# Layer norms, attention and two passes of top-two expert routing

A Trainium2 kernel in raw Bass, and a series of changes to it. Each change is traced through the code, then its result is given.

The kernel runs 64 tiles of 128 rows in eight groups through a top-two expert block, attention and a second expert block, with a layer norm in front of each. `stage_order` fixes at build time one list `STEPS` of transposes (`T`), matmuls (`M`), norms (`N`), attention units and gates; the tensor and scalar engines both follow it. The gpsimd queue scatters normed rows into expert order in DRAM and gathers results back, the sync queue loads and stores the expert blocks, and the vector engine does statistics, gating, attention arithmetic and combines. Small rings hold the data in flight: `T` and `xg` of `NT` and `NX`, `eo` of `NE`, `qk` and `v` of `RING` tiles, and pairs of PSUM banks. Counting semaphores order the engines, with wait values computed from positions such as `T_AT`, `M_AT` and `X_AT`.

## The inputs

The reference program's inputs, by name, type and shape:

~~~text
L0_attn_x: float32 [4, 2048, 256]
L0_attn_Wp: float32 [256, 256]
L0_attn_bp: float32 [256]
L0_attn_Wq: float32 [256, 256]
L0_attn_bq: float32 [256]
L0_attn_Wk: float32 [256, 256]
L0_attn_bk: float32 [256]
L0_attn_Wv: float32 [256, 256]
L0_attn_bv: float32 [256]
L0_attn_Wo: float32 [256, 256]
L0_attn_bo: float32 [256]
L0_ffn_We: float32 [8, 256, 256]
L0_ffn_be: float32 [8, 256]
L0_ffn_Wg: float32 [256, 8]
L0_ffn_bg: float32 [8]
~~~

## The kernel

This version passes the check below. Parts that the changes do not touch are left out, as marked.

~~~python
import concourse.bass as bass
from concourse import mybir
from contextlib import ExitStack
INPUTS = ["L0_attn_x", "L0_attn_Wp", "L0_attn_bp", "L0_attn_Wq", "L0_attn_bq", "L0_attn_Wk", "L0_attn_bk",
          "L0_attn_Wv", "L0_attn_bv", "L0_attn_Wo", "L0_attn_bo", "L0_ffn_We", "L0_ffn_be", "L0_ffn_Wg", "L0_ffn_bg"]
B, S, D, H, E = 4, 2048, 256, 16, 8
DH = D // H
PART = 128
TILES = B * S // PART
ROWS = S // TILES
KB = D // PART
BANK = 512
EPS = 1e-5
FFN1, FFN2 = 0, 1
LN1, LN2, LN3 = range(3)
LN_OF_FFN = (LN1, LN3)
SIZES = (8,) * 8
NG = len(SIZES)
FIRST = [[sum(SIZES[:g]) for g in range(NG)]]
COUNT = [list(SIZES)]
FIRST.append([max(1, a - 1) for a in FIRST[0]])
COUNT.append([(FIRST[1][g + 1] if g + 1 < NG else TILES + 1) - FIRST[1][g] for g in range(NG)])
MOST = max(COUNT[0] + COUNT[1])
def block_count(f, g):
    return 2 * COUNT[f][g] + E - 1
def x_units(f, g):
    return (block_count(f, g) + 1) // 2
PITCH = 2 * max(x_units(f, g) for f in range(2) for g in range(NG))
PAIRS = TILES // 2
def pairs_of(f, g):
    a = (FIRST[f][g] - f) // 2
    return range(a, a + COUNT[f][g] // 2)
UNITS, UNITS_OF = [], []
# ... lines 34 to 41 left out
EARLY = [len(m) // 2 for m in UNITS_OF]
GATE_OPS = 35
LN_OPS = 13
ATTN_OPS = 16
COMB_OPS = 4
def slot(tile):
    return tile % TILES
def stage_order():
    order = []
    for s in range(-2, NG + 2):
        items = []
        def place(units, lo, hi):
            for i, u in enumerate(units):
                items.append((lo + (hi - lo) * i / max(len(units) - 1, 1), u))
        if 0 <= s - 2 < NG:
            place([("X", FFN2, s - 2, i) for i in range(x_units(FFN2, s - 2))], 0.00, 0.36)
        if 0 <= s - 1 < NG:
            h = s - 1
            place([("S", u) for u in UNITS_OF[h][EARLY[h]:]], 0.07, 0.24)
            pairs, early = pairs_of(FFN2, h), sum(UNITS[u][1] for u in UNITS_OF[h][:EARLY[h]]) // 2
            place([("O", P) for P in pairs[:early]], 0.03, 0.14)
            place([("O", P) for P in pairs[early:]], 0.25, 0.37)
            place([("A", FFN2, P) for P in pairs_of(FFN2, h)], 0.53, 0.61)
            place([("R", FFN2, h)], 0.68, 0.68)
            place([("G", FFN2, h)], 0.66, 0.66)
        if 0 <= s < NG:
            place([("B", P) for P in pairs_of(FFN1, s)], 0.43, 0.66)
            place([("S", u) for u in UNITS_OF[s][:EARLY[s]]], 0.78, 0.90)
        if 0 <= s + 1 < NG:
            place([("X", FFN1, s + 1, i) for i in range(x_units(FFN1, s + 1))], 0.39 if s >= 1 else 0.0, 0.99 if s >= 1 else 0.44)
        if 0 <= s + 2 < NG:
            first = -0.9 if s < 0 else 0.0
            place([("A", FFN1, P) for P in pairs_of(FFN1, s + 2)], 0.74 + first, 0.82 + first)
            place([("G", FFN1, s + 2)], 0.87 + first, 0.87 + first)
            place([("R", FFN1, s + 2)], 0.89 + first, 0.89 + first)
        if s == -2:
# ... lines 78 to 83 left out
    for i, u in enumerate(flat):
        if u[0] not in "AOBX":
            if held and u[0] == "R":
                steps.append(("M", held))
                held = None
            steps.append((u[0], u))
            continue
        if held and not (u[0] == "X" or held[0] == "X" or u[0] == held[0] != "O"):
            steps.append(("M", held))
            held = None
        steps.append(("T", u))
        if held:
            steps.append(("M", held))
        held = u
    steps.append(("M", held))
    with_norms, ts = [], [k for k, st in enumerate(steps) if st[0] == "T"]
    at = {}
    for n, k in enumerate(ts):
        if steps[k][1][0] in "AB":
            k0 = ts[max(n - 2, 0)]
            k0 = max([k0] + [i + 1 for i in range(k0, k) if steps[i][0] in "RW" or
                             (steps[k][1][0] == "B" and steps[i][0] == "M" and
                              steps[i][1][:2] == ("X", FFN1) and steps[k][1][1] in pairs_of(FFN1, steps[i][1][2])) or
                             (steps[k][1][:2] == ("A", FFN2) and steps[i][0] == "T" and steps[i][1][0] == "O")])
            at.setdefault(k0, []).append(steps[k][1])
    for k, st in enumerate(steps):
        for u in at.get(k, ()):
            with_norms.append(("N", u))
        with_norms.append(st)
    return with_norms
STEPS = stage_order()
T_AT = {u: n for n, u in enumerate(u for what, u in STEPS if what == "T")}
M_AT = {u: n for n, u in enumerate(u for what, u in STEPS if what == "M")}
X_ORDER = [u for what, u in STEPS if what == "T" and u[0] == "X"]
X_AT = {u: n for n, u in enumerate(X_ORDER)}
assert [u for what, u in STEPS if what == "M"] == [u for what, u in STEPS if what == "T"]
S_AT = {u[1]: n for n, u in enumerate(u for what, u in STEPS if what == "S")}
assert all(S_AT[u] == u for u in S_AT)
R_ORDER = [(u[1], u[2]) for what, u in STEPS if what == "R"]
SMALL_BEFORE = dict(zip(R_ORDER, [None] + R_ORDER))
assert [u[1:] for what, u in STEPS if what == "M" and u[0] == "A"] == [(f, P) for f, g in R_ORDER for P in pairs_of(f, g)]
GATHER_ORDER = []
# ... lines 126 to 130 left out
GATHER_AT = {fp: n for n, fp in enumerate(GATHER_ORDER)}
NT, NX, NE, NGB, RING = 3, 3, 3, 3, 10
LN2_HALVES = [(g, h) for g in range(NG) for h in range(2)]
NORMED_OF = {(f, g): FFN2 if (f, g) == (FFN1, 1) else f for f in range(2) for g in range(NG)}
NORMED_BEFORE = {(FFN1, 2): (FFN1, 0), (FFN2, 0): (FFN1, 1)}
NORMED_BEFORE.update({(f, g): (f, g - 1) for f in range(2) for g in range(1, NG) if (f, g) not in ((FFN1, 1), (FFN1, 2))})
def tiles_before(f, g, parity=None):
    return sum(COUNT[f][i] for i in range(g) if parity is None or i % 2 == parity)
def build(nc, x, Wp, bp, Wq, bq, Wk, bk, Wv, bv, Wo, bo, We, be, Wg, bg, out):
    f32, bf16, u32, i32 = mybir.dt.float32, mybir.dt.bfloat16, mybir.dt.uint32, mybir.dt.int32
    ACT, ALU, AX = mybir.ActivationFunctionType, mybir.AluOpType, mybir.AxisListType
    with ExitStack() as ctx:
        def sb(name, shape, dt=f32):
            return ctx.enter_context(nc.sbuf_tensor(name, shape, dt))
        def pb(name):
            return ctx.enter_context(nc.psum_tensor(name, [PART, BANK], f32))
        def sem(name):
            return ctx.enter_context(nc.semaphore(name))
        def dram(name, shape, dt=f32):
            return nc.dram_tensor(name, shape, dt).ap()
# ... lines 151 to 164 left out
        T = [sb(f"T{c}", [PART, 2, KB, PART]) for c in range(NT)]
# ... lines 166 to 241 left out
        def x_blocks(u):
            _, f, g, i = u
            return 2 * i, min(2, block_count(f, g) - 2 * i)
        def group_of(f, P):
            return next(g for g in range(NG) if P in pairs_of(f, g))
        def rows_of(there, f, g):
            return there[f][g % 2][0:PART * block_count(f, g), :]
        def block_rows(there, f, g):
            return rows_of(there, f, g).rearrange("(p n) d -> p n d", n=block_count(f, g))
        def gate_value(f, g, k):
            return GATE_OPS * g + k
        @block.sync
        def _(sp):
            def first_loads():
                sp.dma_start(be_raw[:], be.rearrange("e (c n) -> (e c) n", n=16)).then_inc(be_loaded, 16)
                sp.dma_start(wg[:], Wg.rearrange("(k p) e -> p k e", p=PART)).then_inc(small_loaded, 16)
                for w, W in enumerate((Wq, Wk, Wv, Wo, Wp)):
                    sp.dma_start(w_raw[:, w, :, :], W.rearrange("(k p) n -> p k n", p=PART)).then_inc(
                        w_loaded if w < 4 else wp_loaded, 16)
                for k in range(KB):
                    sp.dma_start(we[:, k, :].rearrange("p (e n) -> p e n", e=E),
                                 We[:, k * PART:(k + 1) * PART, :].rearrange("e p n -> p e n")).then_inc(we_loaded, 16)
                for q in range(2, TILES // 4):
                    sp.dma_start(res[:, 4 * q:4 * q + 4, :], x_tiles[:, 4 * q:4 * q + 4, :]).then_inc(x_loaded[q], 16)
# ... lines 266 to 279 left out
            def load_step(j):
                u = X_ORDER[j]
                _, f, g, i = u
                b0, nb = x_blocks(u)
                if i == 0:
                    sp.wait_ge(scattered[f][g % 2], 32 * (tiles_before(f, g, g % 2) + COUNT[f][g]))
                if j >= NX:
                    sp.wait_ge(tr_done, T_AT[X_ORDER[j - NX]] + 1)
                sp.dma_start(xg[j % NX][:, 0:nb, :], block_rows(xs, f, g)[:, b0:b0 + nb, :]
                             ).then_inc(xg_loaded[j % NX], 16)
            def store_step(j):
                u = X_ORDER[j]
                _, f, g, i = u
                b0, nb = x_blocks(u)
                sp.wait_ge(block_copied, j + 1)
                if i == 0 and g >= 2:
                    sp.wait_ge(comb_ops[f], COMB_OPS * pairs_of(f, g - 2).stop)
                sp.dma_start(block_rows(ys, f, g)[:, b0:b0 + nb, :], eo[j % NE][:, 0:nb, :]
                             ).then_inc(eo_stored[j % NE], 16)
            def out_step(P):
                sp.wait_ge(comb_ops[FFN2], COMB_OPS * (P + 1))
                if P < PAIRS - 1:
                    sp.dma_start(out_tiles[:, 2 * P + 1:2 * P + 3, :], res[:, 2 * P + 1:2 * P + 3, :]).then_inc(y_stored, 16)
                else:
                    sp.dma_start(out_tiles[:, TILES - 1, :], res[:, TILES - 1, :]).then_inc(y_stored, 16)
                    for b in range(B):
                        sp.dma_start(out_rows[b, 1:ROWS, 0, :], res[ROWS * b:ROWS * (b + 1) - 1, 0, :]).then_inc(y_stored, 16)
                    sp.dma_start(out_rows[:, 0, 0, :], res[ROWS - 1:PART:ROWS, 0, :]).then_inc(y_stored, 16)
            def wrap_out_step():
                sp.wait_ge(mix_copied, 3)
                sp.wait_ge(normed_done[LN2], 1)
                for there, here in ((wrap_qk, qk[:, 0:2].rearrange("p t w n -> p t (w n)")), (wrap_v, v[:, 0:2]), (wrap_x1, res[:, 0])):
                    for b in range(B):
                        sp.dma_start(there[ROWS * b:ROWS * (b + 1) - 1], here[ROWS * b + 1:ROWS * (b + 1)]).then_inc(wrap_stored, 16)
                        sp.dma_start(there[ROWS * (b + 1) - 1:ROWS * (b + 1)], here[ROWS * b:ROWS * b + 1]).then_inc(wrap_stored, 16)
            def wrap_in_step():
                sp.wait_ge(wrap_stored, 16 * 6 * B)
                sp.wait_ge(attn_ops, ATTN_OPS * (len(UNITS) - 2))
                c = TILES % RING
                sp.dma_start(qk[:, c:c + 2].rearrange("p t w n -> p t (w n)"), wrap_qk).then_inc(wrap_loaded, 16)
                sp.dma_start(v[:, c:c + 2], wrap_v).then_inc(wrap_loaded, 16)
                sp.dma_start(res[:, 0], wrap_x1).then_inc(wrap_loaded, 16)
            def loaded_by(j):
                ahead = min(j + NX, len(X_ORDER))
                while X_ORDER[ahead - 1][1:3] != X_ORDER[j][1:3] and X_ORDER[ahead - 1][1] == X_ORDER[j][1] == FFN2:
                    ahead -= 1
                return ahead
            asked = 0
            for j, u in enumerate(X_ORDER):
                _, f, g, i = u
                if f == FFN1 and i == 0 and g == 2:
                    wrap_out_step()
                if f == FFN2 and i == 0 and g >= 1:
                    for P in pairs_of(FFN2, g - 1):
                        out_step(P)
                if f == FFN2 and i == 0 and g == NG - 2:
                    wrap_in_step()
                while asked < loaded_by(j):
                    load_step(asked)
                    asked += 1
                store_step(j)
            for P in pairs_of(FFN2, NG - 1):
                out_step(P)
            sp.wait_ge(y_stored, 16 * (PAIRS - 1 + 1 + B + 1))
        @block.gpsimd
        def _(pool):
            nc.gpsimd.memset(ident[:], 0.0).then_inc(ident_set, 1)
            pool.wait_ge(ident_set, 1)
            nc.gpsimd.affine_select(out=ident[:], in_=ident[:], compare_op=ALU.not_equal, fill=1.0, base=0,
                                    pattern=[[-1, PART]], channel_multiplier=1).then_inc(ident_set, 1)
            nc.gpsimd.iota(count_up[:], pattern=[[1, 32]], base=0, channel_multiplier=0).then_inc(tables_set, 1)
            nc.gpsimd.memset(one_row[:], 1.0)
            nc.gpsimd.memset(idle[:], 0.0)
            nc.gpsimd.memset(normed2[:, 0], 0.0)
            nc.gpsimd.memset(ones[:], 1.0).then_inc(zeros_set, 1)
            pool.wait_ge(zeros_set, 1)
            nc.gpsimd.affine_select(out=below[:], in_=ones[:], compare_op=ALU.is_gt, fill=0.0, base=0,
                                    pattern=[[1, PART]], channel_multiplier=-1).then_inc(tables_set, 1)
            nc.gpsimd.memset(be_rows[:], 0.0).then_inc(zeros_set, 1)
            pool.dma_start(bg_all[:], bg.partition_broadcast(PART)).then_inc(bias_loaded, 16)
            for k in range(KB):
# ... lines 361 to 365 left out
            def scatter_step(f, g):
                n = COUNT[f][g]
                pool.wait_ge(gate_ops[f], gate_value(f, g, 29))
                behind = 2 if f == FFN1 else 1
                if g < behind:
                    pool.wait_ge(xs_zeroed[g if f == FFN1 else 2], 16)
                else:
                    pool.wait_ge(tr_done, T_AT[("X", f, g - behind, x_units(f, g - behind) - 1)] + 1)
                for t in range(n):
                    for k in range(2):
                        at = k * n + t
                        nc.gpsimd.indirect_dma_start(
                            out=rows_of(xs, f, g), out_offset=bass.IndirectOffsetOnAxis(ap=rows[f][g % 2][:, at:at + 1], axis=0),
                            in_=normed[NORMED_OF[f, g]][:, t, :], in_offset=None).then_inc(scattered[f][g % 2], 16)
            def gather_step(f, g):
                n = COUNT[f][g]
                last = X_AT[("X", f, g, x_units(f, g) - 1)]
                for j in range(last - NE + 1, last + 1):
                    pool.wait_ge(eo_stored[j % NE], 16 * (j // NE + 1))
                for i, P in enumerate(pairs_of(f, g)):
                    r = GATHER_AT[f, P]
                    if r >= NGB:
                        fb, Pb = GATHER_ORDER[r - NGB]
                        pool.wait_ge(comb_ops[fb], COMB_OPS * (Pb + 1))
                    for t in range(2):
                        for k in range(2):
                            at = k * n + 2 * i + t
                            nc.gpsimd.indirect_dma_start(
                                out=gathered_rows[r % NGB][:, k, t, :], out_offset=None, in_=rows_of(ys, f, g),
                                in_offset=bass.IndirectOffsetOnAxis(ap=rows[f][g % 2][:, at:at + 1], axis=0)
                            ).then_inc(gathered[r % NGB], 16)
# ... lines 397 to 406 left out
        def _(pe):
            pe.wait_ge(ident_set, 2)
            def transpose_step(u):
                n, kind = T_AT[u], u[0]
                bank = tr_bank[n % 2]
                if kind == "A":
                    f, P = u[1:]
                    g = group_of(f, P)
                    pe.wait_ge(normed_done[LN_OF_FFN[f]], 2 * (P + 1))
                    t0 = 2 * P + f - FIRST[f][g]
                    source = [normed[NORMED_OF[f, g]][:, t0 + t, :] for t in range(2)]
# ... lines 418 to 429 left out
                if n >= 2:
                    pe.wait_ge(tr_copied, n - 1)
                for t, rows_ in enumerate(source):
                    for k in range(KB):
# ... lines 434 to 437 left out
            def experts_step(f, g, i):
                b0, nb = 2 * i, min(8, block_count(f, g) - 2 * i)
                pe.wait_ge(gate_ops[f], gate_value(f, g, 35))
                _, values = nc.values_load_multi_w_load_instructions(
                    expert_at[f][g % 2][0:1, b0:b0 + nb], engines=(mybir.EngineType.PE,), min_val=0, max_val=(E - 1) * D,
                    skip_runtime_bounds_check_because="the table is the least of the count and E - 1, times D")
                for b in range(nb):
                    expert_reg[b0 + b] = values[b]
            def block_step(u):
                _, f, g, i = u
                j = X_AT[u]
                if i % 4 == 0:
                    experts_step(f, g, i)
                pe.wait_ge(tr_copied, T_AT[u] + 1)
                if j >= 2:
                    pe.wait_ge(block_copied, j - 1)
                b0, nb = x_blocks(u)
                xT, bank = T[T_AT[u] % NT], block_bank[j % 2]
# ... lines 456 to 461 left out
                                            start=False, stop=True)
                last.then_inc(m_done, 1)
            def logits_step(u):
                _, f, P = u
                g = group_of(f, P)
                pe.wait_ge(tr_copied, T_AT[u] + 1)
                if P == pairs_of(f, g).start and SMALL_BEFORE[f, g]:
                    fb, gb = SMALL_BEFORE[f, g]
                    pe.wait_ge(gate_ops[fb], gate_value(fb, gb, 16))
                nT = T[T_AT[u] % NT]
                for t in range(2):
                    c = f * MOST * E + (2 * P + f - FIRST[f][g] + t) * E
                    for k in range(KB):
                        last = nc.tensor.matmul(small_bank[:, c:c + E], nT[:, t, k, :], wg[:, k, :],
                                                start=(k == 0), stop=(k == KB - 1))
                last.then_inc(m_done, 1)
            def qkv_step(u):
                P = u[1]
                pe.wait_ge(tr_copied, T_AT[u] + 1)
                nT = T[T_AT[u] % NT]
                for m in range(3):
                    r = 3 * P + m
                    if r >= 2:
                        pe.wait_ge(mix_copied, r - 1)
                    bank = mix_bank[r % 2]
                    if m < 2:
# ... lines 488 to 496 left out
            def projection_step(u):
                P = u[1]
                pe.wait_ge(tr_copied, T_AT[u] + 1)
                if P >= 1:
                    pe.wait_ge(x2_done, P)
                aT = T[T_AT[u] % NT]
                for t in range(2):
                    for k in range(KB):
                        nc.tensor.matmul(proj_bank[:, t * D:(t + 1) * D], aT[:, t, k, :], wo[:, k, :], start=(k == 0), stop=False)
                    last = nc.tensor.matmul(proj_bank[:, t * D:(t + 1) * D], ones[:], bias_rows[:, 2 * D:3 * D], start=False, stop=True)
                last.then_inc(m_done, 1)
            def prefix_step(f, g):
                n = COUNT[f][g]
                pe.wait_ge(gate_ops[f], gate_value(f, g, 13))
                c = 2 * MOST * E * (1 + f)
                nc.tensor.matmul(small_bank[:, c:c + n * E], below[:], mask[f][:, 0:n * E], start=True, stop=True)
                nc.tensor.matmul(small_bank[:, c + n * E:c + 2 * n * E], ones[:], mask[f][:, 0:n * E],
                                 start=True, stop=True).then_inc(prefix_done[f], 1)
# ... lines 515 to 557 left out
            for what, u in STEPS:
# ... lines 559 to 562 left out
                elif what == "R":
                    if u == ("R", FFN1, 0):
                        pe.wait_ge(zeros_set, 1)
                        pe.wait_ge(tables_set, 2)
                    prefix_step(u[1], u[2])
                elif what == "M" and u[0] == "X":
                    if not blocks_waited:
                        pe.wait_ge(we_loaded, 16 * KB)
                        pe.wait_ge(be_rows_loaded, 16)
                        blocks_waited = True
                    block_step(u)
                elif what == "M" and u[0] == "A":
                    if not small_waited:
                        pe.wait_ge(small_loaded, 16)
                        small_waited = True
                    logits_step(u)
                elif what == "M" and u[0] == "B":
                    if not qkv_waited:
                        pe.wait_ge(bias_ops, 8)
                        qkv_waited = True
                    qkv_step(u)
# ... lines 584 to 586 left out
        def _(act):
            def normalise_step(u):
                if u[0] == "B":
                    P = u[1]
                    g = group_of(FFN1, P)
                    first = pairs_of(FFN1, g).start
                    half = 2 * g + (P - first >= (len(pairs_of(FFN1, g)) + 1) // 2)
                    act.wait_ge(ln_ops[LN2], LN_OPS * (half + 1))
                    if P == 0:
                        for zeroed in xs_zeroed:
                            act.wait_ge(zeroed, 16)
                    if P >= 2:
                        act.wait_ge(tr_done, T_AT[("B", P - 2)] + 1)
                    for t in range(2):
                        at = 2 * (P - first) + t
                        nc.scalar.activation(normed2[:, P % 2, t, :], res[:, slot(2 * P + t), :], ACT.Identity,
                                             scale=rstd[:, LN2, at:at + 1], bias=shift[:, LN2, at:at + 1]).then_inc(normed_done[LN2], 1)
                    return
                _, f, P = u
                g, ln = group_of(f, P), LN_OF_FFN[f]
                act.wait_ge(ln_ops[ln], LN_OPS * (g + 1))
                if P == pairs_of(f, g).start and (f, g) in NORMED_BEFORE:
                    fb, gb = NORMED_BEFORE[f, g]
                    act.wait_ge(scattered[fb][gb % 2], 32 * (tiles_before(fb, gb, gb % 2) + COUNT[fb][gb]))
                for t in range(2):
                    at = 2 * P + f + t - FIRST[f][g]
                    nc.scalar.activation(normed[NORMED_OF[f, g]][:, at, :], res[:, slot(2 * P + f + t), :], ACT.Identity,
                                         scale=rstd[:, ln, at:at + 1], bias=shift[:, ln, at:at + 1]).then_inc(normed_done[ln], 1)
            def copy_step(u):
                n = T_AT[u]
                act.wait_ge(tr_done, n + 1)
                if n >= NT:
                    act.wait_ge(m_done, n - NT + 1)
                nt = x_blocks(u)[1] if u[0] == "X" else 2
                nc.scalar.copy(T[n % NT][:, 0:nt].rearrange("p t k n -> p (t k n)"), tr_bank[n % 2][:, 0:nt * D]).then_inc(tr_copied, 1)
            def block_out_step(u):
                j = X_AT[u]
                nb = x_blocks(u)[1]
                act.wait_ge(m_done, M_AT[u] + 1)
                if j >= NE:
                    act.wait_ge(eo_stored[j % NE], 16 * (j // NE))
                nc.scalar.copy(eo[j % NE][:, 0:nb].rearrange("p t n -> p (t n)"), block_bank[j % 2][:, 0:nb * D]).then_inc(block_copied, 1)
            def qkv_out_step(u):
                P = u[1]
                if 2 * P >= RING:
                    needed = 2 * P + 1 - (RING - 1)
                    done = next(w for w, (a, m) in enumerate(UNITS) if a <= needed < a + m) + 1
                    act.wait_ge(attn_ops, ATTN_OPS * done)
                if 2 * P == RING:
                    act.wait_ge(wrap_stored, 16 * 6 * B)
                for m in range(2):
                    act.wait_ge(qk_done, 2 * P + m + 1)
                    nc.scalar.copy(qk[:, (2 * P + m) % RING].rearrange("p w n -> p (w n)"), mix_bank[(3 * P + m) % 2][:, :]).then_inc(mix_copied, 1)
                act.wait_ge(m_done, M_AT[u] + 1)
                c = (2 * P) % RING
                nc.scalar.copy(v[:, c:c + 2].rearrange("p t n -> p (t n)"), mix_bank[(3 * P + 2) % 2][:, :]).then_inc(mix_copied, 1)
            def second_step(f, g):
                n = COUNT[f][g]
                act.wait_ge(gate_ops[f], gate_value(f, g, 14))
                nc.scalar.activation(second[f][:, 0:n], margin[f][:, 0:n], ACT.Exp).then_inc(second_done[f], 1)
            def exp_step(w):
                n = UNITS[w][1]
                act.wait_ge(attn_ops, ATTN_OPS * w + 7)
                nc.scalar.activation(prob[:, :, 0:n * H], score[:, :, 0:n * H], ACT.Exp, scale=DH ** -0.5).then_inc(exp_done, 1)
            def setup_step(stage):
                if stage == 1:
                    act.wait_ge(setup_pe, 1)
                    for k in range(KB):
                        nc.scalar.copy(wT_qk[:, k, :], mix_bank[k][:, :]).then_inc(setup_act, 1)
                    nc.scalar.copy(wT_v, block_bank[0][:, :].rearrange("p (k n) -> p k n", k=KB)).then_inc(setup_act, 1)
                    nc.scalar.copy(wo[:], proj_bank[:, :].rearrange("p (k n) -> p k n", k=KB)).then_inc(setup_act, 1)
                elif stage == 2:
                    act.wait_ge(setup_pe, 2)
                    for k in range(KB):
                        nc.scalar.copy(wqkv[:, k, 0:2 * D], mix_bank[k][:, :]).then_inc(setup_act, 1)
                    nc.scalar.copy(wqkv[:, :, 2 * D:3 * D], block_bank[0][:, :].rearrange("p (k n) -> p k n", k=KB)).then_inc(setup_act, 1)
                elif stage == 4:
                    act.wait_ge(setup_pe, 4)
                    nc.scalar.copy(bv_wide, mix_bank[0][:, 0:KB * PART].rearrange("p (k n) -> p k n", k=KB)).then_inc(setup_act, 1)
            for what, u in STEPS:
                if what == "W":
# ... lines 668 to 681 left out
        def _(dve):
            def await_apart(s, value):
                dve.wait_ge(s, value)
                nc.vector.tensor_copy(idle[:, 0:1], idle[:, 1:2])
            def stats_step(ln, tile, at, n_before):
                nc.vector.bn_stats(stats[:, ln, at], res[:, slot(tile), :]).then_inc(stat_done[ln], 1)
# ... lines 688 to 690 left out
                def after(k):
                    dve.wait_ge(done, base + k)
# ... lines 693 to 718 left out
            def ln1_step(g):
                for t in range(COUNT[FFN1][g]):
                    tile = FIRST[FFN1][g] + t
                    if tile % 4 == 0 or t == 0:
                        dve.wait_ge(x_loaded[tile // 4], 16)
                    stats_step(LN1, tile, t, tile)
                rstd_step(LN1, g, 0, COUNT[FFN1][g], FIRST[FFN1][g])
            def gate_step(f, g):
                ops, n = gate_ops[f], COUNT[f][g]
                def after(k):
                    dve.wait_ge(ops, gate_value(f, g, k))
                def wide(ap):
                    return ap.unsqueeze(2).to_broadcast([PART, n, E])
# ... lines 732 to 735 left out
                nc.vector.tensor_tensor(L, small_bank[:, c:c + n * E].rearrange("p (t e) -> p t e", e=E),
                                        bg_all[:].unsqueeze(1).to_broadcast([PART, n, E]), ALU.add).then_inc(ops, 1)
                after(1)
                nc.vector.tensor_reduce(top[:, 0, 0:n], L, AX.X, ALU.max).then_inc(ops, 1)
                after(2)
                nc.vector.tensor_tensor(is_top[:, 0, 0:n], L, wide(top[:, 0, 0:n]), ALU.is_equal).then_inc(ops, 1)
                after(3)
                nc.vector.tensor_tensor(rank_top[:, 0, 0:n], is_top[:, 0, 0:n], rank, ALU.mult).then_inc(ops, 1)
                after(4)
                nc.vector.tensor_reduce(top_rank[:, 0, 0:n], rank_top[:, 0, 0:n], AX.X, ALU.min).then_inc(ops, 1)
                after(5)
                nc.vector.tensor_tensor(hot[f][:, 0, 0:n], rank_top[:, 0, 0:n], wide(top_rank[:, 0, 0:n]), ALU.is_equal).then_inc(ops, 1)
                after(6)
                nc.vector.scalar_tensor_tensor(out=L2, in0=hot[f][:, 0, 0:n], scalar=-3e38, in1=L, op0=ALU.mult, op1=ALU.add).then_inc(ops, 1)
                after(7)
                nc.vector.tensor_reduce(top[:, 1, 0:n], L2, AX.X, ALU.max).then_inc(ops, 1)
                after(8)
                nc.vector.tensor_tensor(is_top[:, 1, 0:n], L2, wide(top[:, 1, 0:n]), ALU.is_equal).then_inc(ops, 1)
                after(9)
                nc.vector.tensor_tensor(rank_top[:, 1, 0:n], is_top[:, 1, 0:n], rank, ALU.mult).then_inc(ops, 1)
                after(10)
                nc.vector.tensor_reduce(top_rank[:, 1, 0:n], rank_top[:, 1, 0:n], AX.X, ALU.min).then_inc(ops, 1)
                after(11)
                nc.vector.tensor_tensor(hot[f][:, 1, 0:n], rank_top[:, 1, 0:n], wide(top_rank[:, 1, 0:n]), ALU.is_equal).then_inc(ops, 1)
                after(12)
                nc.vector.tensor_tensor(mask[f][:, 0:n * E].rearrange("p (e t) -> p t e", e=E), hot[f][:, 0, 0:n], hot[f][:, 1, 0:n],
                                        ALU.add).then_inc(ops, 1)
                nc.vector.tensor_tensor(margin[f][:, 0:n], top[:, 1, 0:n], top[:, 0, 0:n], ALU.subtract).then_inc(ops, 1)
            def sort_step(f, g):
                ops, n, par, nb = gate_ops[f], COUNT[f][g], g % 2, block_count(f, g)
                m = n * E
                def after(k):
                    dve.wait_ge(ops, gate_value(f, g, k))
                c = 2 * MOST * E * (1 + f)
                dve.wait_ge(prefix_done[f], g + 1)
                nc.vector.tensor_tensor_scan(before[:, 1:1 + m], one_row[:, 0:m], small_bank[:, c + m:c + 2 * m], 0.0,
                                             ALU.mult, ALU.add).then_inc(ops, 1)
                after(15)
                nc.vector.tensor_tensor(place_[:, 0:m], small_bank[:, c:c + m], before[:, 0:m], ALU.add).then_inc(ops, 1)
                nc.vector.tensor_tensor(expert_count[:], before[:, n:m + 1:n], before[:, 0:m:n], ALU.subtract).then_inc(ops, 1)
                after(17)
                nc.vector.tensor_tensor(reached[:, :, 0:n], expert_count[:].unsqueeze(2).to_broadcast([PART, E, n]),
                                        full_blocks[:, 0:n].unsqueeze(1).to_broadcast([PART, E, n]), ALU.is_gt).then_inc(ops, 1)
                after(18)
                nc.vector.tensor_reduce(blocks_of[:], reached[:, :, 0:n], AX.X, ALU.add).then_inc(ops, 1)
                after(19)
                nc.vector.tensor_tensor_scan(block_end[:, 1:1 + E], one_row[:, 0:E], blocks_of[:], 0.0, ALU.mult, ALU.add).then_inc(ops, 1)
                after(20)
                nc.vector.scalar_tensor_tensor(out=offset[:], in0=block_end[:, 0:E], scalar=float(PART), in1=before[:, 0:m:n],
                                               op0=ALU.mult, op1=ALU.subtract).then_inc(ops, 1)
                after(21)
                nc.vector.tensor_tensor(place_[:, 0:m].rearrange("p (e t) -> p e t", e=E), place_[:, 0:m].rearrange("p (e t) -> p e t", e=E),
                                        offset[:].unsqueeze(2).to_broadcast([PART, E, n]), ALU.add).then_inc(ops, 1)
                after(22)
                for k in range(2):
                    nc.vector.tensor_tensor(placed[:, k, 0:n], hot[f][:, k, 0:n], place_[:, 0:m].rearrange("p (e t) -> p t e", e=E),
                                            ALU.mult).then_inc(ops, 1)
                after(24)
                nc.vector.tensor_reduce(position[:, 0:2 * n].rearrange("p (k t) -> p k t", k=2), placed[:, :, 0:n], AX.X, ALU.add).then_inc(ops, 1)
                after(25)
                nc.vector.tensor_copy(position_int[:, 0:2 * n], position[:, 0:2 * n]).then_inc(ops, 1)
# ... lines 797 to 800 left out
                nc.vector.tensor_scalar(out=block_back[:, 0:2 * n], in0=block_no[:, 0:2 * n], scalar1=float(1 - PART * nb), scalar2=None,
                                        op0=ALU.mult).then_inc(ops, 1)
                after(28)
                if g >= 2:
                    dve.wait_ge(comb_ops[f], COMB_OPS * pairs_of(f, g - 2).stop)
                nc.vector.scalar_tensor_tensor(out=rows[f][par][:, 0:2 * n], in0=position[:, 0:2 * n], scalar=float(nb),
                                               in1=block_back[:, 0:2 * n], op0=ALU.mult, op1=ALU.add).then_inc(ops, 1)
                dve.wait_ge(second_done[f], g + 1)
                nc.vector.tensor_scalar(out=twice[f][:, 0:n], in0=second[f][:, 0:n], scalar1=1.0, scalar2=2.0,
                                        op0=ALU.add, op1=ALU.mult).then_inc(ops, 1)
                after(30)
                nc.vector.reciprocal(share[f][par][:, 0, 0:n], twice[f][:, 0:n]).then_inc(ops, 1)
                after(31)
                nc.vector.tensor_tensor(share[f][par][:, 1, 0:n], share[f][par][:, 0, 0:n], second[f][:, 0:n], ALU.mult).then_inc(ops, 1)
                nc.vector.tensor_tensor(ended[:, 0:nb], numbers[0:1, 0:nb].unsqueeze(2).to_broadcast([1, nb, E]),
                                        block_end[0:1, 1:1 + E].unsqueeze(1).to_broadcast([1, nb, E]), ALU.is_ge).then_inc(ops, 1)
                after(33)
                nc.vector.tensor_reduce(ended_count[:, 0:nb], ended[:, 0:nb], AX.X, ALU.add).then_inc(ops, 1)
                after(34)
                nc.vector.tensor_scalar(out=expert_at[f][par][:, 0:nb], in0=ended_count[:, 0:nb], scalar1=float(E - 1), scalar2=float(D),
                                        op0=ALU.min, op1=ALU.mult).then_inc(ops, 1)
            def combine_step(f, P):
                r, g = GATHER_AT[f, P], group_of(f, P)
                done, base = comb_ops[f], COMB_OPS * P
                at = 2 * P + f - FIRST[f][g]
                dve.wait_ge(gathered[r % NGB], 64 * (r // NGB + 1))
                for k in range(2):
                    for t in range(2):
                        if k == 1:
                            dve.wait_ge(done, base + 1 + t)
                        row = res[:, slot(2 * P + f + t), :]
                        nc.vector.scalar_tensor_tensor(out=row, in0=gathered_rows[r % NGB][:, k, t, :], scalar=share[f][g % 2][:, k, at + t:at + t + 1],
                                                       in1=row, op0=ALU.mult, op1=ALU.add).then_inc(done, 1)
            def combine1_step(g, half):
                pairs = pairs_of(FFN1, g)
                cut = (len(pairs) + 1) // 2
                mine = pairs[:cut] if half == 0 else pairs[cut:]
                for P in mine:
                    combine_step(FFN1, P)
                    for t in range(2):
                        dve.wait_ge(comb_ops[FFN1], COMB_OPS * P + 3 + t)
                        stats_step(LN2, 2 * P + t, 2 * (P - pairs.start) + t, 2 * P)
                if mine:
                    rstd_step(LN2, 2 * g + half, 2 * (mine.start - pairs.start), 2 * len(mine), 2 * mine.start)
            def runs(a, b, n):
                cuts = sorted({0, n} | {t for t in range(1, n) if (a + t) % RING == 0 or (b + t) % RING == 0})
                return [(t0, t1, (a + t0) % RING, (b + t0) % RING) for t0, t1 in zip(cuts, cuts[1:])]
# ... lines 848 to 860 left out
                def after(k):
                    dve.wait_ge(attn_ops, done + k)
# ... lines 863 to 881 left out
                def after(k):
                    dve.wait_ge(attn_ops, done + k)
# ... lines 884 to 907 left out
            def x2_step(P):
                dve.wait_ge(m_done, M_AT[("O", P)] + 1)
                if P == PAIRS - 1:
                    dve.wait_ge(wrap_loaded, 16 * 3)
                    for t in range(2):
                        last = nc.vector.tensor_tensor(res[:, slot(2 * P + 1 + t), :], proj_bank[:, t * D:(t + 1) * D],
                                                       res[:, slot(2 * P + 1 + t), :], ALU.add)
                    last.then_inc(x2_done, 1)
                else:
                    both = res[:, 2 * P + 1:2 * P + 3, :].rearrange("p t n -> p (t n)")
                    nc.vector.tensor_tensor(both, proj_bank[:, :], both, ALU.add).then_inc(x2_done, 1)
            def residual_step(h, w):
                a, n = UNITS[w]
                for P in range((a - 1) // 2, (a + n - 1) // 2):
                    x2_step(P)
                    dve.wait_ge(x2_done, P + 1)
                    for t in range(2):
                        tile = 2 * P + 1 + t
                        stats_step(LN3, tile, tile - FIRST[FFN2][h], tile)
            def be_step():
                dve.wait_ge(be_loaded, 16)
                nc.vector.tensor_copy(be_parts[:, 0], be_raw[:]).then_inc(be_ops, 1)
                dve.wait_ge(be_ops, 1)
                nc.vector.tensor_tensor(be_rest[:, 0], be_raw[:], be_parts[:, 0], ALU.subtract).then_inc(be_ops, 1)
                dve.wait_ge(be_ops, 2)
                nc.vector.tensor_copy(be_parts[:, 1], be_rest[:, 0]).then_inc(be_ops, 1)
                dve.wait_ge(be_ops, 3)
                nc.vector.tensor_tensor(be_rest[:, 1], be_rest[:, 0], be_parts[:, 1], ALU.subtract).then_inc(be_ops, 1)
                dve.wait_ge(be_ops, 4)
                nc.vector.tensor_copy(be_parts[:, 2], be_rest[:, 1]).then_inc(be_ops, 1)
# ... lines 938 to 1009 left out
def kernel(**inputs):
# ... lines 1011 to 1015 left out
    for name in INPUTS:
        a = np.ascontiguousarray(inputs[name])
        arrays[f"in_{name}"] = a
        args.append(nc.dram_tensor(f"in_{name}", a.shape, mybir.dt.from_np(a.dtype), kind="ExternalInput").ap())
    out = nc.dram_tensor("out_x", (B, S, D), mybir.dt.float32, kind="ExternalOutput").ap()
# ... lines 1021 to 1023 left out
~~~

## The check

Each version is built for the chip and then run in the instruction-level simulator with its race detector on. The run must end, and the outputs must be finite and agree with the reference within bounds. A version can fail by a data race (a PSUM bank conflict among them), a semaphore race, a deadlock, NaN or inf, wrong values, a read of memory that it has not written, or a refusal by the build. The simulator fills memory that was never written with NaN and refuses most reads of bytes that still belong to an earlier tile.

## Change 1, to the kernel above

This one passes the check and is taken as given; some later changes start from it.

~~~diff
--- before.py
+++ after.py
@@ -58,9 +58,7 @@
         if 0 <= s - 1 < NG:
             h = s - 1
             place([("S", u) for u in UNITS_OF[h][EARLY[h]:]], 0.07, 0.24)
-            pairs, early = pairs_of(FFN2, h), sum(UNITS[u][1] for u in UNITS_OF[h][:EARLY[h]]) // 2
-            place([("O", P) for P in pairs[:early]], 0.03, 0.14)
-            place([("O", P) for P in pairs[early:]], 0.25, 0.37)
+            place([("O", P) for P in pairs_of(FFN2, h)], 0.03, 0.37)
             place([("A", FFN2, P) for P in pairs_of(FFN2, h)], 0.53, 0.61)
             place([("R", FFN2, h)], 0.68, 0.68)
             place([("G", FFN2, h)], 0.66, 0.66)
@@ -68,7 +66,7 @@
             place([("B", P) for P in pairs_of(FFN1, s)], 0.43, 0.66)
             place([("S", u) for u in UNITS_OF[s][:EARLY[s]]], 0.78, 0.90)
         if 0 <= s + 1 < NG:
-            place([("X", FFN1, s + 1, i) for i in range(x_units(FFN1, s + 1))], 0.39 if s >= 1 else 0.0, 0.99 if s >= 1 else 0.44)
+            place([("X", FFN1, s + 1, i) for i in range(x_units(FFN1, s + 1))], 0.39, 0.99)
         if 0 <= s + 2 < NG:
             first = -0.9 if s < 0 else 0.0
             place([("A", FFN1, P) for P in pairs_of(FFN1, s + 2)], 0.74 + first, 0.82 + first)
~~~

## Change 2, on top of change 1

~~~diff
--- before.py
+++ after.py
@@ -66,7 +66,7 @@
             place([("B", P) for P in pairs_of(FFN1, s)], 0.43, 0.66)
             place([("S", u) for u in UNITS_OF[s][:EARLY[s]]], 0.78, 0.90)
         if 0 <= s + 1 < NG:
-            place([("X", FFN1, s + 1, i) for i in range(x_units(FFN1, s + 1))], 0.39, 0.99)
+            place([("X", FFN1, s + 1, i) for i in range(x_units(FFN1, s + 1))], 0.39 if s >= 1 else 0.0, 0.99 if s >= 1 else 0.44)
         if 0 <= s + 2 < NG:
             first = -0.9 if s < 0 else 0.0
             place([("A", FFN1, P) for P in pairs_of(FFN1, s + 2)], 0.74 + first, 0.82 + first)
@@ -100,8 +100,7 @@
         if steps[k][1][0] in "AB":
             k0 = ts[max(n - 2, 0)]
             k0 = max([k0] + [i + 1 for i in range(k0, k) if steps[i][0] in "RW" or
-                             (steps[k][1][0] == "B" and steps[i][0] == "M" and
-                              steps[i][1][:2] == ("X", FFN1) and steps[k][1][1] in pairs_of(FFN1, steps[i][1][2])) or
+                             (steps[k][1][0] == "B" and steps[i][0] == "M" and steps[i][1][:2] == ("X", FFN1)) or
                              (steps[k][1][:2] == ("A", FFN2) and steps[i][0] == "T" and steps[i][1][0] == "O")])
             at.setdefault(k0, []).append(steps[k][1])
     for k, st in enumerate(steps):
~~~

The change restores the earlier FFN1 `X` window for stages below 1 and puts the norm of a `B` unit behind any FFN1 `X` matmul step in its look-back. Two things are to be checked: whether each `block_out_step` now ahead of `normalise_step` finishes without needing that norm, and whether `load_step` finds its `scattered` count reachable in the first stages.

In stage 0 the window 0.0 to 0.44 puts `X` units 9, 10 and 11 of FFN1 group 1 at 0.36, 0.40 and 0.44, and `B` unit 0 at 0.43. The look-back from `ts[max(n - 2, 0)]` starts at the transpose of unit 9 and holds the matmul steps of units 8 and 9, so the norm now stands right before its own transpose. Unit 9 is j = 21. Its `block_out_step` waits for a matmul that PE issues ahead of that transpose, and for `eo_stored[0]` at 112, the seventh store, j = 18. In stage s the FFN1 blocks are of group s + 1, whose sort asks for combines up to group s - 1; none needs a norm of group s.

`scatter_step` adds 32 per tile, so groups 0 and 1 need 256 each on separate parities. Gate and prefix of group 1 stand at -0.03 and -0.01 of stage -1, before any `X` unit, and `sort_step` asks for `comb_ops` only at `g >= 2`. Group 2 needs 512: its load, j = 24, precedes store 22, and its sort rests on stores 9 to 11, while the units at j = 22 and 23, which stand ahead of its gate, need only stores 19 and 20. Every count is reachable.

Verdict: it passes the check.

Result: the version passed the check.

## Change 3, to the kernel above

~~~diff
--- before.py
+++ after.py
@@ -315,16 +315,12 @@
             def wrap_in_step():
                 sp.wait_ge(wrap_stored, 16 * 6 * B)
                 sp.wait_ge(attn_ops, ATTN_OPS * (len(UNITS) - 2))
-                c = TILES % RING
-                sp.dma_start(qk[:, c:c + 2].rearrange("p t w n -> p t (w n)"), wrap_qk).then_inc(wrap_loaded, 16)
-                sp.dma_start(v[:, c:c + 2], wrap_v).then_inc(wrap_loaded, 16)
+                sp.dma_start(qk[:, 0:2].rearrange("p t w n -> p t (w n)"), wrap_qk).then_inc(wrap_loaded, 16)
+                sp.dma_start(v[:, 0:2], wrap_v).then_inc(wrap_loaded, 16)
                 sp.dma_start(res[:, 0], wrap_x1).then_inc(wrap_loaded, 16)
-            def loaded_by(j):
-                ahead = min(j + NX, len(X_ORDER))
-                while X_ORDER[ahead - 1][1:3] != X_ORDER[j][1:3] and X_ORDER[ahead - 1][1] == X_ORDER[j][1] == FFN2:
-                    ahead -= 1
-                return ahead
-            asked = 0
+            for j in range(NX - 1):
+                load_step(j)
+            seen = set()
             for j, u in enumerate(X_ORDER):
                 _, f, g, i = u
                 if f == FFN1 and i == 0 and g == 2:
@@ -334,9 +330,8 @@
                         out_step(P)
                 if f == FFN2 and i == 0 and g == NG - 2:
                     wrap_in_step()
-                while asked < loaded_by(j):
-                    load_step(asked)
-                    asked += 1
+                if j + NX - 1 < len(X_ORDER):
+                    load_step(j + NX - 1)
                 store_step(j)
             for P in pairs_of(FFN2, NG - 1):
                 out_step(P)
@@ -350,7 +345,7 @@
             nc.gpsimd.iota(count_up[:], pattern=[[1, 32]], base=0, channel_multiplier=0).then_inc(tables_set, 1)
             nc.gpsimd.memset(one_row[:], 1.0)
             nc.gpsimd.memset(idle[:], 0.0)
-            nc.gpsimd.memset(normed2[:, 0], 0.0)
+            nc.gpsimd.memset(eo[0][:], 0.0)
             nc.gpsimd.memset(ones[:], 1.0).then_inc(zeros_set, 1)
             pool.wait_ge(zeros_set, 1)
             nc.gpsimd.affine_select(out=below[:], in_=ones[:], compare_op=ALU.is_gt, fill=0.0, base=0,
@@ -375,7 +370,7 @@
                     for k in range(2):
                         at = k * n + t
                         nc.gpsimd.indirect_dma_start(
-                            out=rows_of(xs, f, g), out_offset=bass.IndirectOffsetOnAxis(ap=rows[f][g % 2][:, at:at + 1], axis=0),
+                            out=xs[f][g % 2], out_offset=bass.IndirectOffsetOnAxis(ap=rows[f][g % 2][:, at:at + 1], axis=0),
                             in_=normed[NORMED_OF[f, g]][:, t, :], in_offset=None).then_inc(scattered[f][g % 2], 16)
             def gather_step(f, g):
                 n = COUNT[f][g]
~~~

The change loads the wrapped tiles into slots 0 and 1 of `qk` and `v`, prefetches `NX - 1` loads across groups, zeroes `eo[0]` instead of `normed2[:, 0]`, and scatters into unsliced `xs`. Two things are to be checked: whether attention reads the wrapped tiles from the slots `wrap_in_step` fills, and whether the source that zeroes `xs` has been written before it is read.

`qkv_out_step` stores tile t of `qk` and `v` in slot t % `RING`, and `runs` forms its read slots as `(a + t) % RING`. With `TILES` = 64 and `RING` = 10 the wrapped tiles 64 and 65 are looked for in slots 4 and 5, while the new `wrap_in_step` fills slots 0 and 1, where tiles 60 and 61 lie. That is a fault, but `wrap_in_step` runs only before the first block of FFN2 group `NG - 2`, near the end.

The line `nc.gpsimd.memset(normed2[:, 0], 0.0)` is gone, and `eo[0]` is zeroed instead. No DMA source in the diff changes to match. `normalise_step` at `P == 0` still waits for each `xs_zeroed` before it overwrites `normed2[:, 0]`, which marks that buffer as the source of the zeroing transfers. This norm is the first remaining write to `normed2`, and its own wait places it after them.

So the zeroing of `xs` reads `normed2` bytes that nothing has written. `scatter_step` for group 0 waits on that zeroing, so this read comes long before the wrapped tiles.

Verdict: it reads memory that it has not written, or goes out of bounds.

Result: the version read memory that it had not written, or went out of bounds.

~~~text
RuntimeError: Attempt to read data for sbuf tensor normed2 (id: 25) accessed memory that's uninitialized
~~~

## Change 4, on top of change 2

~~~diff
--- before.py
+++ after.py
@@ -462,9 +462,8 @@
                 _, f, P = u
                 g = group_of(f, P)
                 pe.wait_ge(tr_copied, T_AT[u] + 1)
-                if P == pairs_of(f, g).start and SMALL_BEFORE[f, g]:
-                    fb, gb = SMALL_BEFORE[f, g]
-                    pe.wait_ge(gate_ops[fb], gate_value(fb, gb, 16))
+                if P == pairs_of(f, g).start and g >= 1:
+                    pe.wait_ge(gate_ops[f], gate_value(f, g - 1, 1))
                 nT = T[T_AT[u] % NT]
                 for t in range(2):
                     c = f * MOST * E + (2 * P + f - FIRST[f][g] + t) * E
@@ -589,9 +588,6 @@
                     first = pairs_of(FFN1, g).start
                     half = 2 * g + (P - first >= (len(pairs_of(FFN1, g)) + 1) // 2)
                     act.wait_ge(ln_ops[LN2], LN_OPS * (half + 1))
-                    if P == 0:
-                        for zeroed in xs_zeroed:
-                            act.wait_ge(zeroed, 16)
                     if P >= 2:
                         act.wait_ge(tr_done, T_AT[("B", P - 2)] + 1)
                     for t in range(2):
@@ -602,12 +598,11 @@
                 _, f, P = u
                 g, ln = group_of(f, P), LN_OF_FFN[f]
                 act.wait_ge(ln_ops[ln], LN_OPS * (g + 1))
-                if P == pairs_of(f, g).start and (f, g) in NORMED_BEFORE:
-                    fb, gb = NORMED_BEFORE[f, g]
-                    act.wait_ge(scattered[fb][gb % 2], 32 * (tiles_before(fb, gb, gb % 2) + COUNT[fb][gb]))
+                if P == pairs_of(f, g).start and g >= 1:
+                    act.wait_ge(scattered[f][(g - 1) % 2], 32 * (tiles_before(f, g - 1, (g - 1) % 2) + COUNT[f][g - 1]))
                 for t in range(2):
                     at = 2 * P + f + t - FIRST[f][g]
-                    nc.scalar.activation(normed[NORMED_OF[f, g]][:, at, :], res[:, slot(2 * P + f + t), :], ACT.Identity,
+                    nc.scalar.activation(normed[f][:, at, :], res[:, slot(2 * P + f + t), :], ACT.Identity,
                                          scale=rstd[:, ln, at:at + 1], bias=shift[:, ln, at:at + 1]).then_inc(normed_done[ln], 1)
             def copy_step(u):
                 n = T_AT[u]
@@ -625,17 +620,17 @@
                 nc.scalar.copy(eo[j % NE][:, 0:nb].rearrange("p t n -> p (t n)"), block_bank[j % 2][:, 0:nb * D]).then_inc(block_copied, 1)
             def qkv_out_step(u):
                 P = u[1]
-                if 2 * P >= RING:
-                    needed = 2 * P + 1 - (RING - 1)
+                if 2 * P >= 8:
+                    needed = 2 * P + 1 - 7
                     done = next(w for w, (a, m) in enumerate(UNITS) if a <= needed < a + m) + 1
                     act.wait_ge(attn_ops, ATTN_OPS * done)
-                if 2 * P == RING:
+                if P == 4:
                     act.wait_ge(wrap_stored, 16 * 6 * B)
                 for m in range(2):
                     act.wait_ge(qk_done, 2 * P + m + 1)
-                    nc.scalar.copy(qk[:, (2 * P + m) % RING].rearrange("p w n -> p (w n)"), mix_bank[(3 * P + m) % 2][:, :]).then_inc(mix_copied, 1)
+                    nc.scalar.copy(qk[:, (2 * P + m) % 8].rearrange("p w n -> p (w n)"), mix_bank[(3 * P + m) % 2][:, :]).then_inc(mix_copied, 1)
                 act.wait_ge(m_done, M_AT[u] + 1)
-                c = (2 * P) % RING
+                c = (2 * P) % 8
                 nc.scalar.copy(v[:, c:c + 2].rearrange("p t n -> p (t n)"), mix_bank[(3 * P + 2) % 2][:, :]).then_inc(mix_copied, 1)
             def second_step(f, g):
                 n = COUNT[f][g]
@@ -768,18 +763,18 @@
                 nc.vector.tensor_tensor_scan(before[:, 1:1 + m], one_row[:, 0:m], small_bank[:, c + m:c + 2 * m], 0.0,
                                              ALU.mult, ALU.add).then_inc(ops, 1)
                 after(15)
-                nc.vector.tensor_tensor(place_[:, 0:m], small_bank[:, c:c + m], before[:, 0:m], ALU.add).then_inc(ops, 1)
                 nc.vector.tensor_tensor(expert_count[:], before[:, n:m + 1:n], before[:, 0:m:n], ALU.subtract).then_inc(ops, 1)
-                after(17)
+                after(16)
                 nc.vector.tensor_tensor(reached[:, :, 0:n], expert_count[:].unsqueeze(2).to_broadcast([PART, E, n]),
                                         full_blocks[:, 0:n].unsqueeze(1).to_broadcast([PART, E, n]), ALU.is_gt).then_inc(ops, 1)
+                after(17)
+                nc.vector.tensor_reduce(blocks_of[:], reached[:, :, 0:n], AX.X, ALU.add).then_inc(ops, 1)
                 after(18)
-                nc.vector.tensor_reduce(blocks_of[:], reached[:, :, 0:n], AX.X, ALU.add).then_inc(ops, 1)
+                nc.vector.tensor_tensor_scan(block_end[:, 1:1 + E], one_row[:, 0:E], blocks_of[:], 0.0, ALU.mult, ALU.add).then_inc(ops, 1)
                 after(19)
-                nc.vector.tensor_tensor_scan(block_end[:, 1:1 + E], one_row[:, 0:E], blocks_of[:], 0.0, ALU.mult, ALU.add).then_inc(ops, 1)
-                after(20)
                 nc.vector.scalar_tensor_tensor(out=offset[:], in0=block_end[:, 0:E], scalar=float(PART), in1=before[:, 0:m:n],
                                                op0=ALU.mult, op1=ALU.subtract).then_inc(ops, 1)
+                nc.vector.tensor_tensor(place_[:, 0:m], small_bank[:, c:c + m], before[:, 0:m], ALU.add).then_inc(ops, 1)
                 after(21)
                 nc.vector.tensor_tensor(place_[:, 0:m].rearrange("p (e t) -> p e t", e=E), place_[:, 0:m].rearrange("p (e t) -> p e t", e=E),
                                         offset[:].unsqueeze(2).to_broadcast([PART, E, n]), ALU.add).then_inc(ops, 1)
~~~

The change writes norms to `normed[f]`, uses a ring of 8 in `qkv_out_step`, alters waits in `logits_step` and `normalise_step`, and moves the `place_` add later. Two things are to be checked: whether transposes and scatters read the `normed` buffer that `normalise_step` wrote, and whether the attention steps index `qk` and `v` by the same ring as `qkv_out_step`.

`NORMED_OF` maps every pair (f, g) to f except (FFN1, 1), which it maps to FFN2. `transpose_step` takes its source from `normed[NORMED_OF[f, g]]`, and `scatter_step` does the same with `in_=`. `normalise_step` now writes `normed[f]`, so the norms of FFN1 group 1 go to `normed[0]` while both readers use `normed[1]`.

Group 0 supplies the first four transposes, n = 0 to 3. Pair 4, the first of group 1, is n = 4 and uses `tr_bank[0]`. Its wait for `normed_done[LN1]` at 2 * (4 + 1) = 10 is completed by two writes to the wrong buffer. Nothing has yet written `normed[1]`; its first norms are those of FFN2 group 0 in stage 1, while this transpose stands in stage -1. Two tiles of `KB` = 2 blocks of 128 columns fill all 512 columns of the bank with the simulator's NaN.

The ring is a second fault: `qkv_out_step` wraps at 8 and `runs` at `RING` = 10, so tile 8 lands in slot 0 instead of 8. It belongs to pair 4 of the `B` units, in stage 1, and is met later.

Verdict: it produces NaN or inf.

Result: the version produced NaN or inf.

~~~text
NonfiniteError: tr_bank0 has 65536 nan elements, 100%
~~~

## Change 5, to the kernel above

~~~diff
--- before.py
+++ after.py
@@ -102,8 +102,7 @@
         if steps[k][1][0] in "AB":
             k0 = ts[max(n - 2, 0)]
             k0 = max([k0] + [i + 1 for i in range(k0, k) if steps[i][0] in "RW" or
-                             (steps[k][1][0] == "B" and steps[i][0] == "M" and
-                              steps[i][1][:2] == ("X", FFN1) and steps[k][1][1] in pairs_of(FFN1, steps[i][1][2])) or
+                             (steps[k][1][0] == "B" and steps[i][0] == "M" and steps[i][1][:2] == ("X", FFN1)) or
                              (steps[k][1][:2] == ("A", FFN2) and steps[i][0] == "T" and steps[i][1][0] == "O")])
             at.setdefault(k0, []).append(steps[k][1])
     for k, st in enumerate(steps):
~~~

The change puts the norm of a `B` unit behind any FFN1 `X` matmul step in its look-back, rather than only those of its own group. Two things are to be checked: whether each `block_out_step` now ahead of `normalise_step` can finish without `normed_done[LN2]` from that norm, and whether every norm still precedes the transpose that reads its `normed2` slot.

In stage 0 the FFN1 group 1 `X` units 9, 10 and 11 stand at 0.36, 0.40 and 0.44 and `B` unit 0 at 0.43. Its look-back starts at the transpose of unit 9, so the matmul steps of units 8 and 9 now come first. `block_out_step` for unit 9, j = 21, waits for `m_done`, which PE raises ahead of that `B` transpose, and for `eo_stored[0]` at 16 * 7, given by store 18. Store 18 follows loads up to j = 20. In stage s these blocks belong to group s + 1, and their sort asks for combines up to group s - 1. The delayed norm belongs to group s, so no block ahead of it waits for its `normed_done[LN2]`; `wrap_out_step` asks for a count of 1 there, but only after store 23.

The index i runs over `range(k0, k)`, so i + 1 is at most k, and the last loop appends `("N", u)` before the step at that index. Each norm thus stays ahead of its transpose. Slot `P % 2` is rewritten only after `tr_done` passes the transpose of `P - 2`, which stands earlier. Pairs 2 and 3 now share one position, right before pair 2's transpose; pairs 0 and 1 are already transposed there.

Verdict: it passes the check.

Result: the version passed the check.

## Change 6, on top of change 1

~~~diff
--- before.py
+++ after.py
@@ -66,7 +66,7 @@
             place([("B", P) for P in pairs_of(FFN1, s)], 0.43, 0.66)
             place([("S", u) for u in UNITS_OF[s][:EARLY[s]]], 0.78, 0.90)
         if 0 <= s + 1 < NG:
-            place([("X", FFN1, s + 1, i) for i in range(x_units(FFN1, s + 1))], 0.39, 0.99)
+            place([("X", FFN1, s + 1, i) for i in range(x_units(FFN1, s + 1))], 0.39 if s >= 1 else 0.0, 0.99 if s >= 1 else 0.44)
         if 0 <= s + 2 < NG:
             first = -0.9 if s < 0 else 0.0
             place([("A", FFN1, P) for P in pairs_of(FFN1, s + 2)], 0.74 + first, 0.82 + first)
~~~

The change restores the FFN1 `X` window of 0.0 to 0.44 for stages below 1 and leaves the single `O` window in place. Two things are to be checked: whether `load_step` in the first stages can meet its `scattered` wait without a store queued behind it, and whether each `O` unit still follows the `S` units and `x2_done` count it needs.

Before `store_step(j)` of an FFN1 unit the sync queue has asked for loads up to j + 2. `X` units of FFN1 groups 0, 1 and 2 are j = 0 to 11, 12 to 23 and 24 to 35. Group 1's first load stands before store 10 and needs `scattered[0][1]` at 32 * 8 = 256; gate and prefix of group 1 stand at -0.03 and -0.01 of stage -1, ahead of every block, and `sort_step` asks for no combine below `g >= 2`. Group 2's first load stands before store 22 and needs 512. Its sort waits for `comb_ops[FFN1]` at 16, which rests on stores 9 to 11, and units 22 and 23 need only stores 19 and 20. Nothing queued behind a load is asked for.

`O` units start at stage 1, where the window is 0.39 to 0.99 either way, so their order against the `S` units is that of the version it starts from. Ahead of `O` unit 0 stand 12 `A`, 24 `X` and 4 `B` matmuls, so `x2_step(0)` asks for `m_done` 41. The test `u[0] == held[0] != "O"` puts an `O` matmul before the transpose of an `O` unit that is the next one transposed, and an `A`, `B` or `X` unit in between issues it as well, so the projection behind `x2_done` P is always issued.

Verdict: it passes the check.

Result: the version passed the check.
